# A change to a kernel

A Trainium2 kernel in raw Bass. Each change is traced through the code before it is run; then its result is given, and at the end why.

## The inputs

From the reference program:

~~~python
kernel_name = 'mk_gnn_resnorm_d4_gnn_r16_a645b5'
~~~

The reference program's inputs, by name, type and shape:

~~~text
x: float32 [3125, 64]
src: int32 [100000]
dst: int32 [100000]
edge_attr_4: float32 [100000, 4]
edge_type_9: int32 [100000]
node_vec: float32 [3125]
L0_gnn_Wq: float32 [64, 64]
L0_gnn_bq: float32 [64]
L0_gnn_Wk: float32 [64, 64]
L0_gnn_bk: float32 [64]
L0_gnn_Wv: float32 [64, 64]
L0_gnn_bv: float32 [64]
L0_gnn_Wo: float32 [64, 64]
L0_gnn_bo: float32 [64]
L0_gnn_Wf: float32 [64, 64]
L0_gnn_bf: float32 [64]
L0_gnn_gamma: float32 [64]
L0_gnn_beta: float32 [64]
L1_gnn_W: float32 [64, 64]
L1_gnn_We: float32 [3, 64]
L1_gnn_be: float32 [64]
L1_gnn_Wpre: float32 [192, 64]
L1_gnn_bpre: float32 [64]
L1_gnn_Wpost: float32 [832, 64]
L1_gnn_bpost: float32 [64]
L1_gnn_Wih: float32 [64, 192]
L1_gnn_bih: float32 [192]
L1_gnn_Whh: float32 [64, 192]
L1_gnn_bhh: float32 [192]
L2_gnn_W1a: float32 [64, 128]
L2_gnn_b1a: float32 [128]
L2_gnn_W1b: float32 [128, 128]
L2_gnn_b1b: float32 [128]
L2_gnn_W2a: float32 [128, 128]
L2_gnn_b2a: float32 [128]
L2_gnn_W2b: float32 [128, 128]
L2_gnn_b2b: float32 [128]
L2_gnn_Wlin: float32 [128, 64]
L2_gnn_blin: float32 [64]
L3_gnn_weights: float32 [3, 18, 64, 64]
L3_gnn_biases: float32 [3, 18, 64]
~~~

## The kernel

This version passes the check below. Parts that the changes do not touch are left out, as marked.

~~~python
from contextlib import ExitStack, nullcontext
import concourse.bass as bass
from concourse import mybir
F32 = mybir.dt.float32
BF16 = mybir.dt.bfloat16
I32 = mybir.dt.int32
I16 = mybir.dt.int16
U8 = mybir.dt.uint8
ALU = mybir.AluOpType
ACT = mybir.ActivationFunctionType
X_AXIS = mybir.AxisListType.X
P = 128
N, E, C, R = 3125, 100000, 64, 9
NB = 25
NP = NB * P
# ... lines 16 to 20 left out
ROW = 125
NROW = E // ROW
# ... lines 23 to 26 left out
GW = 512
# ... lines 28 to 35 left out
GROUPS = [list(range(g, min(g + 4, NB))) for g in range(0, NB, 4)]
BIASED = 7
PAIRS = [list(range(g, min(g + 2, NB))) for g in range(0, NB, 2)]
def build(nc, a, out):
    dram = lambda name, shape, dt=F32: nc.dram_tensor(name, shape, dt, kind="Internal").ap()
# ... lines 41 to 51 left out
    b_tab = dram("b_tab", [NP, C])
# ... lines 53 to 56 left out
    with ExitStack() as ctx:
        sb = lambda name, shape, dt=F32: ctx.enter_context(nc.sbuf_tensor(name, shape, dt))
        sem = lambda name: ctx.enter_context(nc.semaphore(name))
# ... lines 60 to 83 left out
        earlier = at(25150, P, NB, NB)
# ... lines 85 to 93 left out
        ownR = at(7296, P, NB, 3 * C)
# ... lines 95 to 110 left out
        mpR = at(22100, P, NB, C)
        sR = at(23700, P, NB, C)
# ... lines 113 to 128 left out
        T1 = sb("T1", [P, NP])
        T2 = sb("T2", [P, NP])
        prodL3 = [at(14400, P, 2 * R * C), T1[:, 13 * P:13 * P + 2 * R * C]]
        acc2 = T2[:, 1024:1024 + NB * C].rearrange("p (b c) -> p b c", c=C)
        ring2 = lambda k, gi, n: T2[:, 1024 * k + GW * (gi % 2):1024 * k + GW * (gi % 2) + P * n]
        xN = sb("xN", [P, NB, C])
        x1R = sb("x1R", [P, NB, C])
# ... lines 136 to 170 left out
        part = at(24000, ROW, NROW)
# ... lines 172 to 215 left out
        Wabm = sb("Wabm", [C + 1, 3 * C])
# ... lines 217 to 233 left out
        tp = ctx.enter_context(nc.psum_tensor("tp", [P, 2, 512], F32))
        mm = ctx.enter_context(nc.psum_tensor("mm", [P, 2, 512], F32))
        l3 = ctx.enter_context(nc.psum_tensor("l3", [P, 3, 512], F32))
        hist = ctx.enter_context(nc.psum_tensor("hist", [P, 512], F32))
# ... lines 238 to 248 left out
        tp_full, tp_evac = sem("tp_full"), sem("tp_evac")
        mm_full, mm_evac = sem("mm_full"), sem("mm_evac")
        act_q, act_r = sem("act_q"), sem("act_r")
        stage_out = [sem(f"stage_out{k}") for k in range(NSTAGE)]
        stage_ready, we_spread = sem("stage_ready"), sem("we_spread")
        own_in = sem("own_in")
# ... lines 255 to 260 stand in the diff
        hist_in, hist_oh, hist_mm, hist_done, hist_out = (
            sem(n) for n in ("hist_in", "hist_oh", "hist_mm", "hist_done", "hist_out"))
        cnt_in = sem("cnt_in")
        l3_full, l3_used, final_done, final_out = (sem(n) for n in ("l3_full", "l3_used", "final_done", "final_out"))
        ones_back = sem("ones_back")
        lin_biased = sem("lin_biased")
        bias_clear, rel_in, rel_sorted = sem("bias_clear"), sem("rel_in"), sem("rel_sorted")
        cntT_full, cntT_ready, bias_full, bias_ready, resid_ready = (
            sem(n) for n in ("cntT_full", "cntT_ready", "bias_full", "bias_ready", "resid_ready"))
        l3_usedA, counts_ready, prod_summed = sem("l3_usedA"), sem("counts_ready"), sem("prod_summed")
# ... lines 271 to 275 left out
        a_copied = sem("a_copied")
# ... lines 277 to 279 left out
        at_full, at_ready, at_out = sem("at_full"), sem("at_ready"), sem("at_out")
        at_in = [sem(f"at_in{k}") for k in range(5)]
        parts_ready, conv_full, conv_evac = sem("parts_ready"), sem("conv_full"), sem("conv_evac")
# ... lines 283 to 310 left out
        NCONST = 13
        NW = 41
# ... lines 313 to 319 stand in the diff
        CHUNK_PAIRS = [PAIRS[0:4], PAIRS[4:8], PAIRS[8:]]
        MM_AGG = [MM_MLP[0] - 20 + k for k in (0, 2, 8)]
        MM_GRU = [MM_MLP[0] - 20 + k for k in (4, 11, 15)]
# ... lines 323 to 328 left out
        before_m, behind_m, same, same2 = (at(20000 + EP * k, EP, EP) for k in range(4))
# ... lines 330 to 333 left out
        hsrc_q = at(20250, ROW, NROW, dt=I32)
        WMAX = 64 * (NB - 1) + 32 + SLOTS
# ... lines 336 to 342 stand in the diff
        a_un3 = a_un[:, 0:6 * GW].rearrange("p (k h c) -> p h k c", h=2, c=GW)
        pack_sb = T1[:, NP // 2:NP // 2 + GW].bitcast(I32)
        even_sb = T1[:, NP // 2 + GW:NP // 2 + 2 * GW].bitcast(I32)
        odd_sb = T1[:, NP // 2 + 2 * GW:NP // 2 + 3 * GW].bitcast(I32)
# ... lines 347 to 350 left out
        S = lambda k: small[:, k, :]
# ... lines 352 to 357 left out
        def _(sp):
            dma = sp.dma_start
            row = lambda v: v.rearrange("(a n) -> a n", a=1)
            dma(dst_sb, a["dst"].rearrange("(p n) -> p n", p=EP)).then_inc(edges_in, 16)
            dst_rows = a["dst"].rearrange("(p n) -> p n", p=EP)
            dma(dst_next[0:EP - 1], dst_rows[1:, 0:1], allow_slow_non_contiguous=True).then_inc(edges_in, 16)
            dma(dst_next[EP - 1:], dst_rows[EP - 1:, EW - 1:]).then_inc(edges_in, 16)
            dma(src_sb, a["src"].rearrange("(p n) -> p n", p=EP)).then_inc(edges_in, 16)
            dma(typ_sb, a["edge_type_9"].rearrange("(p n) -> p n", p=EP)).then_inc(edges_in, 16)
            dma(attr_sb, a["edge_attr_4"].rearrange("(p n) c -> p n c", p=EP)).then_inc(edges_in, 16)
            sp.wait_ge(pads_clear, 1)
            dma(xN[0:NV], a["x"].rearrange("(p b) c -> p b c", b=NB)).then_inc(x_in, 16)
            dma(nv[0:NV], a["node_vec"].rearrange("(p b) -> p b", b=NB)).then_inc(x_in, 16)
            sp.wait_ge(unsorted_known, 1)
            flag = sp.value_load(unsorted[0:1, 0:1], min_val=0, max_val=1)
            with sp.If(flag > 0):
                with sp.Fori(0, EP // 2) as i:
                    for u in range(2):
                        sp.wait_ge(chunk_used, 2 * i + u + 1)
                        dma(chunk[u], dst_rows[bass.ds(2 * i + u, 1)].to_broadcast([P, EW])).then_inc(chunk_in[u], 16)
                sp.wait_ge(counts_done, 1)
                dma(ptr_tab.rearrange("(p b) -> p b", b=NB), S(START_)).then_inc(ptr_set, 16)
                sp.wait_ge(sort_out, 48 * EW)
                dma(dst_sb, sorted_dst.rearrange("(p n) a -> p (n a)", p=EP)).then_inc(resorted, 16)
                dma(rec_sb, sorted_rec.rearrange("(p n) c -> p n c", p=EP)).then_inc(resorted, 16)
            sp.wait_ge(dst_final, 1)
            dma(dst_tab.rearrange("(p n) -> p n", p=EP), dst_sb).then_inc(dst_out, 16)
            sp.wait_ge(tmin_cast, 1)
            dma(tmin_tab.rearrange("(p n) -> p n", p=EP), tmin_small).then_inc(tmin_out, 16)
            sp.wait_ge(tmin_out, 16)
            dma(tminB, row(tmin_tab).to_broadcast([P, NROW])).then_inc(tmin_in, 16)
            sp.wait_ge(rec_built, 1)
            dma(rec_tab[0:E, :].rearrange("(p n) c -> p n c", p=EP), rec_sb).then_inc(rec_out, 16)
            dma(rec_tab[E:, :].rearrange("(a n) c -> a (n c)", a=1), zrow[:].bitcast(I32)).then_inc(rec_out, 16)
            kv_rows = kv_tab.rearrange("(p b) c -> p b c", b=NB)
            for k, pair in enumerate(PAIRS):
                s, b = k % NSTAGE, slice(pair[0], pair[-1] + 1)
                sp.wait_ge(stage_ready, k + 1)
                dma(kv_rows[:, b, 0:2 * C], stage[:, s, 0:len(pair)]).then_inc(stage_out[s], 16)
            sp.wait_ge(plan_done, RANKS)
            dma(hsrc, a["src"].rearrange("(p n) -> p n", p=ROW)).then_inc(hist_in, 16)
            dma(htyp, a["edge_type_9"].rearrange("(p n) -> p n", p=ROW)).then_inc(hist_in, 16)
            sp.wait_ge(plan_done, CODES)
            dma(kv_rows[:, :, 2 * C:], codes[:]).then_inc(codes_out, 16)
            sp.wait_ge(plan_done, WORDS)
            dma(step_tab.rearrange("(p n) -> p n", p=P), tabI[:]).then_inc(steps_out, 16)
            sp.wait_ge(steps_out, 16)
            dma(stepW[:], row(step_tab)).then_inc(steps_in, 16)
            sp.wait_ge(info_out, 16 * NB)
            own_rows = own_tab.rearrange("(p b) c -> p b c", b=NB)
            dma(infoR[:].bitcast(F32), own_rows[:, :, 3 * C:]).then_inc(info_in, 16)
            dma(ownR, own_rows[:, :, 0:3 * C]).then_inc(own_in, 16)
# ... lines 410 to 419 stand in the diff
                dma(lin[u][:, 0], lin_rows(i, u)[:, 0:SLOTS]).then_inc(index_in[u], 16)
            def load_attrs(i, u):
                dma(lin[u][:, 1:].rearrange("p k s -> p (k s)"), lin_rows(i, u)[:, SLOTS:]).then_inc(attrs_in[u], 16)
            pairs = sp.value_load(totI[0:1, 0:1], min_val=HI + 1, max_val=STEPS // 2 - 8)
            for u in range(2):
                sp.wait_ge(lin_out[u], 16 * (pairs + 1))
# ... lines 426 to 431 stand in the diff
                load_index(i + 1, u)
                sp.wait_ge(hmin_ready, 2 * i + u + 2)
                load_attrs(i + 1, u)
            with aligned(sp, 0, HI) as i:
                sp.wait_ge(pack_split, i + 1)
                dma(pack_sb, at_pack[bass.ds(i, 1)].rearrange("a p n -> (a p) n")).then_inc(pack_in, 16)
# ... lines 438 to 442 left out
            sp.wait_ge(hist_done, 1)
            dma(cnt_tab.rearrange("(p b) c -> p b c", b=NB),
                histo[:].rearrange("p (b c) -> p b c", c=R)).then_inc(hist_out, 16)
            sp.wait_ge(at_stored, 16 * (NB + 1))
            sp.wait_ge(sums_done, AGG)
            big = sp.value_load(totI[0:1, 2:3], min_val=0, max_val=1)
            with sp.If(big < 1):
                for s in range(2 * NB):
                    if s == FIRST:
                        sp.wait_ge(x_done, X2)
                    if s >= 5:
                        sp.wait_ge(conv_full, s - 4)
                    dma(atL[s % 5], at_tab[s % NB]).then_inc(at_in[s % 5], 16)
        @block.gpsimd
        def _(pool):
# ... lines 458 to 514 left out
            pool.drain()
            pool.affine_select(out=Wslots[:], in_=Wslots[:], compare_op=ALU.is_ge, fill=0.0, base=2,
                               pattern=[[3, SLOTS], [0, C]], channel_multiplier=-1).then_inc(w_diag, 1)
            pool.memset(rel_bias[:], 0.0).then_inc(bias_clear, 1)
# ... lines 519 to 521 left out
            for k in range(NSTAGE):
                pool.wait_ge(stage_out[k], 16 * len(PAIRS[k::NSTAGE]))
# ... lines 524 to 543 left out
                                gather(buf[u][:, s], table, rec[u][:, s, 0:1]).then_inc(L.rows_landed[u], 16)
                pool.wait_ge(L.rec_landed[0], 16 * (pairs + 1))
                pool.sem_inc(pool_steps, 1)
# ... lines 547 to 553 stand in the diff
                pool.reg_mov(listed[u], 0)
            def gather_rows(g, u, turn, done, first=False):
                word = pool.value_load(stepW[0:1, bass.ds(g, 1)], min_val=0, max_val=WMAX)
                left = word & 31
                pool.reg_add(listed[u], listed[u], pool.snap(left * 16))
                pool.wait_ge(index_in[u], 16 * turn)
                pool.wait_ge(LOOP1.free, done)
                pool.sem_inc(pool_steps, 1)
                for s in range(SLOTS):
# ... lines 563 to 565 left out
                    with (pool.If(left >= s + 1) if s else nullcontext()):
                        gather(G1[u][:, s], b_tab, row_of[u][:, s:s + 1]).then_inc(LOOP1.rows_landed[u], 16)
# ... lines 568 to 572 left out
            pool.wait_ge(x_done, X2)
            big = pool.value_load(totI[0:1, 2:3], min_val=0, max_val=1)
            with pool.If(big > 0):
# ... lines 576 to 579 left out
                pool.wait_ge(tp_evac, TP_H1)
# ... lines 581 to 607 left out
        def _(pe):
            ring = {"tp": 0, "mm": 0}
            def transpose_group(aps):
                k = ring["tp"]
                if k >= 2:
                    pe.wait_ge(tp_evac, k - 1)
                for j, ap in enumerate(aps):
                    last = pe.transpose(tp[0:ap.shape[1], k % 2, j * P:(j + 1) * P], ap, ident[:])
                last.then_inc(tp_full, 1)
                ring["tp"] = k + 1
            def transpose_all(src, w=None):
                for g in GROUPS:
                    transpose_group([src(b) for b in g])
                pe.wait_ge(tp_evac, ring["tp"])
            def product_group(parts):
                k = ring["mm"]
                if k >= 2:
                    pe.wait_ge(mm_evac, k - 1)
                for rows, cols, terms in parts:
                    for t, (l, r) in enumerate(terms):
                        last = pe.matmul(mm[0:rows, k % 2, cols[0]:cols[1]], l, r,
                                         start=(t == 0), stop=(t == len(terms) - 1))
                last.then_inc(mm_full, 1)
                ring["mm"] = k + 1
            cols = lambda b: slice(b * P, (b + 1) * P)
# ... lines 633 to 699 left out
            pe.drain().then_inc(at_full, 1)
            pairs = pe.value_load(totI[0:1, 0:1], min_val=HI + 1, max_val=STEPS // 2 - 8)
            def step0(i, u, with_hist):
                if True:
# ... lines 704 to 707 left out
                    with pe.If(new > 0):
                        pe.wait_ge(a_copied, finished(word))
# ... lines 710 to 723 left out
            pe.wait_ge(ohA_ready, 2 * pairs + 1)
            count_slots(onehotA).then_inc(ohA_summed, 1)
# ... lines 726 to 746 stand in the diff
                          start=True, stop=True).then_inc(attrsT_full, 1)
                pe.wait_ge(attrsT_ready, 2 * i + u + 1)
                pe.wait_ge(h_ready, 2 * i + u + 1)
                for j in range(2):
                    last = pe.matmul(mm[:, j, :], eaT[u], Wslots[:, 8 * j:8 * j + 8].rearrange("p s c -> p (s c)"),
# ... lines 752 to 755 left out
            pe.wait_ge(mm_evac, ring["mm"])
# ... lines 757 to 765 left out
            pe.matmul(l3[:, 2, 0:1], ones[:], totF[:, 0:1], start=True, stop=True).then_inc(edges_known, 1)
# ... lines 767 to 771 left out
            def mix_sums(c):
                pe.wait_ge(tp_evac, ring["tp"])
                pe.wait_ge(mm_evac, ring["mm"])
                lo = CHUNKS[c][0][0]
# ... lines 776 to 784 left out
            def gate_products(c):
                pe.wait_ge(tp_evac, ring["tp"])
                pe.wait_ge(mm_evac, ring["mm"])
                for pair in CHUNK_PAIRS[c]:
                    parts = []
# ... lines 790 to 814 left out
            def conv_terms(c, b, lo, hi):
                parts = parts3 if c else parts2
# ... lines 817 to 829 left out
            def first_a(gi):
                pe.wait_ge(tp_evac, zT[gi])
                product_group([(P, (0, P * len(GROUPS[gi])), [(W1a[:], T1[0:C, span(GROUPS[gi])])])])
            def first_b(gi):
                pe.wait_ge(mm_evac, MM_MLP[0] + 2 * gi + 1)
                n = len(GROUPS[gi])
                product_group([(P, (0, P * n), [(W1b[:], ring2(0, gi, n))])])
            def first_h(gi):
                pe.wait_ge(mm_evac, MM_MLP[0] + 2 * gi + 2)
                transpose_group([hT[:, cols(b)] for b in GROUPS[gi]])
            def second_z(gi):
                pe.wait_ge(z_done, NG + gi + 1)
                pe.wait_ge(tp_evac, ring["tp"])
                for j, b in enumerate(GROUPS[gi]):
                    last = pe.transpose(tp[:, 0, j * P:(j + 1) * P], h1R[:, b], ident[:])
                last.then_inc(tp_full, 1)
                ring["tp"] += 1
                zT[gi] = ring["tp"]
            def second_a(gi):
                pe.wait_ge(tp_evac, zT[gi])
# ... lines 850 to 857 stand in the diff
            def second_lin(gi):
                pe.wait_ge(mm_evac, MM_MLP[1] + 3 * gi + 2)
                n = len(GROUPS[gi])
                h2 = ring2(2, gi, n)
                product_group([(P, (C * j, C * (j + 1)), [(h2[:, cols(j)], Wlin[:])]) for j in range(n)])
            def third_x(gi):
                pe.wait_ge(x_done, X2 + gi + 1)
                pe.wait_ge(tp_evac, ring["tp"])
                for j, b in enumerate(GROUPS[gi][::2]):
                    n = min(2, NB - b)
                    last = pe.transpose(tp[0:C * n, 0, j * P:(j + 1) * P],
                                        x1R[:, b:b + n].rearrange("p b c -> p (b c)"), ident[:])
                last.then_inc(tp_full, 1)
                ring["tp"] += 1
                hTs[gi] = ring["tp"]
            def bias_terms():
                w = 2 * R
                pe.wait_ge(counts_ready, 1)
                for q in range(4):
                    lo, hi = BIASED * q, min(BIASED * (q + 1), NB)
# ... lines 878 to 880 left out
            def bias_products():
# ... lines 882 to 884 left out
                for q in range(4):
# ... lines 886 to 888 left out
                    pe.matmul(l3[:, q % 3, 0:C * n], cntT[0:w * n, q * P:(q + 1) * P],
                              rel_bias[0:w * n, 0:n].rearrange("p b c -> p (b c)"), start=True, stop=True).then_inc(
                        bias_full, 1)
            def relations(p, turn):
                if turn == 0 and p % 2 == 0:
                    pe.wait_ge(tp_evac, hTs[p // 2])
# ... lines 895 to 912 stand in the diff
                if conv:
                    pe.wait_ge(parts_ready, 2)
# ... lines 915 to 958 left out
                for s in range(NB):
                    tail = conv and s > 0
                    if tail:
                        if s == 1:
                            pe.wait_ge(tp_evac, TP_H1)
# ... lines 964 to 979 left out
                    for gi, g in enumerate(GROUPS):
# ... lines 981 to 984 left out
                        if s == g[-1] + 4:
                            third_x(gi)
                    if b >= 0:
                        relations(b // 2, 2 * (b % 2))
                second_z(NG - 1)
                second_b(NG - 2)
                relations(8, 1)
# ... lines 992 to 1005 stand in the diff
                        relations(p, turn)
            big = pe.value_load(totI[0:1, 2:3], min_val=0, max_val=1)
# ... lines 1008 to 1014 left out
        def _(act):
            row = lambda v: v.rearrange("(a n) -> a n", a=1)
            ring = {"tp": 0, "mm": 0, "q": 0}
            def copy_transposed(dst, n, width):
                k = ring["tp"]
                act.wait_ge(tp_full, k + 1)
                act.activation(dst, tp[0:width, k % 2, 0:n], ACT.Copy).then_inc(tp_evac, 1)
# ... lines 1022 to 1029 left out
            def w(dst, src):
                nonlocal n
                act.dma_start(dst, src).then_inc(w_in, 16)
# ... lines 1033 to 1077 left out
            act.drain().then_inc(at_ready, 1)
            act.drain().then_inc(at_out, 16)
            pairs = act.value_load(totI[0:1, 0:1], min_val=HI + 1, max_val=STEPS // 2 - 8)
            with aligned(act, 0, pairs) as i:
                for u in range(2):
# ... lines 1083 to 1094 left out
                    for j in range(0, 4, 2):
                        for k in range(2):
                            act.activation(distance[k], colI, ACT.Abs, bias=negcode[u][:, j + k:j + k + 1])
                        act.drain()
# ... lines 1099 to 1102 left out
                        if j == 0:
                            act.drain()
# ... lines 1105 to 1109 left out
            copy_tiles(NB)
            copy_all(T1, C)
            def std(lo=0, hi=NB):
# ... lines 1113 to 1127 stand in the diff
            first, second = ((half[0][0], half[-1][-1] + 1) for half in HALVES)
# ... lines 1129 to 1143 stand in the diff
                act.wait_ge(at_stored, 16 * (i + 1))
                sums = lambda k: edge_sums[:, k, bass.ds(i, 1)]
                act.activation(a_un3[:, 0], digits_of(even_sb)[:, 0:3], ACT.Copy, accum_out=sums(0))
                act.activation(a_un3[:, 1], digits_of(odd_sb)[:, 0:3], ACT.Copy, accum_out=sums(1))
                act.activation(a_un[:, 6 * GW:], digits_of(top_sb)[:, 0], ACT.Copy, accum_out=sums(2))
                act.drain().then_inc(pack_cast, 1)
                act.dma_start(at_tab[bass.ds(i, 1)].rearrange("a p n -> (a p) n"), a_un).then_inc(at_stored, 16)
            def step1(i, u, with_unpack):
                if True:
                    act.wait_ge(attrsT_full, 2 * i + u + 1)
                    act.activation(eaT[u], tp[0:3 * SLOTS, u, 0:P], ACT.Copy).then_inc(attrsT_ready, 1)
# ... lines 1155 to 1162 left out
            act.wait_ge(bias_clear, 1)
# ... lines 1164 to 1175 left out
            def chunk_std(c):
                lo, hi = CHUNKS[c][0][0], CHUNKS[c][-1][-1] + 1
                asked()
                act.activation(agg[:, lo:hi, 3], accS2[:, lo:hi], ACT.Sqrt, bias=epsb[:]).then_inc(act_r, 1)
            def copy_sums(c):
                lo = CHUNKS[c][0][0]
# ... lines 1182 to 1187 left out
            def take_gates(c, first, last):
                lo = CHUNKS[c][0][0]
                for k in range(first, last):
                    pair = CHUNK_PAIRS[c][k]
                    bank = MM_GRU[c] + k
# ... lines 1193 to 1222 left out
            def relu(gi, k, dst, n, bias):
                act.wait_ge(mm_full, k + 1)
                act.activation(dst, mm[:, k % 2, 0:n], ACT.Relu, bias=bcol[:, bias:bias + 1]).then_inc(mm_evac, 1)
# ... lines 1226 to 1250 left out
            def copy_single(dst, n, width):
                act.wait_ge(tp_full, ring["tp"] + 1)
                act.activation(dst, tp[0:width, 0, 0:n], ACT.Copy).then_inc(tp_evac, 1)
                ring["tp"] += 1
            act.wait_ge(counts_ready, 1)
            def scale_terms(b):
                p, side = b // 2, b % 2
                act.wait_ge(l3_full, relation_done(p, 0))
                if b >= 2:
                    act.wait_ge(prod_summed, b - 1)
# ... lines 1261 to 1267 stand in the diff
                lo, hi = BIASED * q, min(BIASED * (q + 1), NB)
                act.wait_ge(bias_full, q + 1)
# ... lines 1270 to 1278 stand in the diff
                    act.activation(cntT[:, 0:3 * P], l3[0:BIASED * 2 * R, 2, 0:3 * P], ACT.Copy)
                    act.activation(cntT[0:rows, 3 * P:], l3[0:rows, 2, 3 * P:], ACT.Copy)
                    act.drain().then_inc(cntT_ready, 1)
                    for q in range(4):
                        take_bias(q)
                for gi, g in enumerate(GROUPS):
# ... lines 1285 to 1287 left out
                    if s == g[-1] + 1:
                        copy_single(ring2(0, gi, n), P * n, P)
                        relu(gi, MM_MLP[1] + 3 * gi, ring2(1, gi, n), P * n, 2)
                    if s == g[-1] + 4:
                        copy_single(T1[:, g[0] * C:g[0] * C + 2 * P], 2 * P, P)
                b = s - LAG
# ... lines 1294 to 1309 stand in the diff
            std(16, 20)
            copy_single(T1[0:C, 12 * P:13 * P], P, C)
            for b in range(22, NB):
                scale_terms(b)
            std(20, 24)
            std(24, 25)
        @block.vector
        def _(dve):
            ring = {"mm": 0, "q": 0, "stage": 0}
            tt, ts, stt, red_ = dve.tensor_tensor, dve.tensor_scalar, dve.scalar_tensor_tensor, dve.tensor_reduce
            d = dve.drain
            def mm_take(fn):
                k = ring["mm"]
# ... lines 1323 to 1331 stand in the diff
            dve.memset(T1[C:C + 1], 1.0)
            dve.memset(Wabm[C:C + 1, 0:2 * C], 0.0)
# ... lines 1334 to 1441 left out
            for n_pair, pair in enumerate(PAIRS):
# ... lines 1443 to 1450 left out
                bank = mm[:, k % 2].rearrange("p (b c) -> p b c", c=4 * C)[:, 0:n]
# ... lines 1452 to 1456 left out
            dve.tensor_copy(edgeB[:].rearrange("p a c -> p (a c)"), mm[:, ring["mm"] % 2, 0:4 * C])
            dve.tensor_copy(Wabm[C:C + 1, 0:C], mm[C:C + 1, ring["mm"] % 2, 0:C])
            dve.tensor_copy(Wslots[:], bm(mm[0:3 * SLOTS, ring["mm"] % 2, 5 * C:6 * C], SLOTS)).then_inc(w_spread, 1)
# ... lines 1460 to 1680 left out
            def type_hots(n, g, t, u):
                dve.wait_ge(hist_mm, g + 1)
                cols = bass.ds(t, 8)
# ... lines 1684 to 1733 left out
                for u in range(2):
                    step0(i, u, True)
            with aligned(dve, HI, pairs) as i:
# ... lines 1737 to 1747 stand in the diff
                d()
                ts(mu, mu, 1.0 / C, None, op0=ALU.mult)
                d()
                tt(dst, src, bc(mu, C), ALU.subtract)
                d()
# ... lines 1753 to 1759 stand in the diff
                d()
            zp = small[:, ZP_:ZP_ + 4, :].rearrange("p a b -> p (a b)").rearrange("p (b h) -> p b h", h=HEADS)
            ts(zp, accV[:, :, C:], 1.0, None, op0=ALU.add)
# ... lines 1763 to 1790 stand in the diff
            ts(S(LOGD_), S(DEGR_), 1.0, None, op0=ALU.max)
            dve.reciprocal(lsum[:, 0:1], lsum[:, 1:2])
# ... lines 1793 to 1800 left out
            dve.wait_ge(mm_evac, ring["mm"])
# ... lines 1802 to 1811 left out
            def add_step(g, u):
                blk = block_in(before)
                parts = ((hh[u], accS, ALU.add, red[:, 0:2 * C]), (hmax[u], accMx, ALU.max, red[:, 2 * C:3 * C]),
# ... lines 1815 to 1866 left out
            def range_of(c):
                lo, hi = CHUNKS[c][0][0], CHUNKS[c][-1][-1] + 1
# ... lines 1869 to 1884 left out
            def out_of(c):
                s, n = range_of(c)
                for k, g in enumerate(CHUNKS[c]):
                    bank = MM_AGG[c] + k
# ... lines 1889 to 1966 left out
            def conv_sum(c, b, acc, w):
                dve.wait_ge(conv_full, NB * c + b + 1)
                red_(acc[:, b], conv_banks[c][b % len(conv_banks[c])][:, 0:3 * w].rearrange("p (k c) -> p c k", k=3),
                     X_AXIS, ALU.add).then_inc(conv_evac, 1)
            def split_h1(gi):
                g = GROUPS[gi]
                s = slice(g[0], g[-1] + 1)
                dve.wait_ge(tp_evac, TP_H1 - 2 * NG + (2 * gi + 2 if gi < NG - 2 else NG + gi + 1))
# ... lines 1975 to 1987 left out
            def third_x(gi):
                g = GROUPS[gi]
                s, n, k = slice(g[0], g[-1] + 1), len(g), MM_MLP[1] + 3 * gi + 2 + (gi == NG - 2)
                if gi == NG - 2:
                    dve.wait_ge(mm_evac, k)
                if gi == 0:
                    dve.wait_ge(lin_biased, 1)
                dve.wait_ge(mm_full, k + 1)
                tt(sR[:, s], xN[:, s], mm[:, k % 2, 0:C * n].rearrange("p (b c) -> p b c", c=C), ALU.add).then_inc(
                    mm_evac, 1)
                d()
                layernorm(x1R, sR, g[0], g[-1] + 1, scr3)
                d().then_inc(x_done, 1)
            def relation_terms(p, turn):
                for side in range(min(2, NB - 2 * p)):
                    b, r = 2 * p + side, SIXTH[turn]
                    if b >= 2:
# ... lines 2005 to 2011 stand in the diff
                for side in range(min(2, NB - 2 * p)):
                    b = 2 * p + side
                    dve.wait_ge(l3_usedA, b + 1)
                    red_(sumL3[:, b], prodL3[side].rearrange("p (c r) -> p c r", c=C), X_AXIS, ALU.add).then_inc(
                        prod_summed, 1)
            def finish(lo, hi):
                d()
                dve.wait_ge(resid_ready, lo // 4 + 1)
                tt(sumL3[:, lo:hi], sumL3[:, lo:hi], relb[:, lo:hi], ALU.add)
                d()
                layernorm(sumL3, sumL3, lo, hi, scr3)
                d().then_inc(final_done, 1)
            def layers(conv):
# ... lines 2025 to 2040 left out
                else:
                    dve.wait_ge(tp_evac, TP_H1)
                    sum_loop(LOOP3, G3, acc3, 2 * C)
                count_all()
                for s in range(NB):
# ... lines 2046 to 2050 left out
                    for gi, g in enumerate(GROUPS):
                        if s == g[-1]:
                            d()
                            w = slice(g[0], s + 1)
                            tt(h1R[:, w], h1R[:, w], acc3[:, w], ALU.add)
                            d().then_inc(z_done, 1)
                        if s == g[-1] + 3:
                            third_x(gi)
# ... lines 2059 to 2071 stand in the diff
                finish(16, 20)
                for p in (10, 11, 12):
                    relation_terms(p, 1)
# ... lines 2075 to 2107 left out
~~~

## The check

Each version is built for the chip and then run in the instruction-level simulator with its race detector on. The run must end, and the outputs must be finite and agree with the reference within bounds. A version can fail by a data race, a semaphore race, a deadlock, NaN or inf, wrong values, a read of memory that it has not written, or a refusal by the build. The simulator fills memory that was never written with NaN and refuses most reads of bytes that still belong to an earlier tile.

## Change 1, to the kernel above

~~~diff
--- before.py
+++ after.py
@@ -255,6 +255,7 @@
         x_done, X1A, X1, X2, X3 = sem("x_done"), 1, 2, 3, 4
         sums_done, WV, AGG, OUT = sem("sums_done"), 1, 2, 5
         ab_done = sem("ab_done")
+        h_summed, feats_added = sem("h_summed"), sem("feats_added")
         b_out, x2_out, h1_out = sem("b_out"), sem("x2_out"), sem("h1_out")
         z_done = sem("z_done")
         edge_full = sem("edge_full")
@@ -313,7 +314,9 @@
         TP_H1 = 8 * len(GROUPS) + 1
         HALVES = [GROUPS[0:3], GROUPS[3:]]
         W1T = T2[0:C, 1100:1100 + C]
-        MM_MLP = [2 + 2 * len(GROUPS) + 3 * len(PAIRS), 2 + 4 * len(GROUPS) + 3 * len(PAIRS)]
+        B_PARTS = [list(range(0, 8)), list(range(8, 12)), list(range(12, 20)), list(range(20, NB))]
+        MM_AB = len(B_PARTS) + len(GROUPS)
+        MM_MLP = [2 + 2 * len(GROUPS) + 2 * len(PAIRS) + MM_AB, 2 + 4 * len(GROUPS) + 2 * len(PAIRS) + MM_AB]
         NG = len(GROUPS)
         LAG = 8
         CHUNKS = [GROUPS[0:2], GROUPS[2:4], GROUPS[4:]]
@@ -336,7 +339,19 @@
         finished = lambda word: nc.s_assert_within(word >> 6, 1, NB - 1)
         SIXTH = (12, 0, 6)
         relation_done = lambda p, turn: 6 * p + 2 * turn + 2 if 2 * p + 1 < NB else 6 * p + turn + 1
-        rel_banks = [l3[:, 0], l3[:, 1], l3[:, 2]]
+        rel_banks = [l3[:, 0], l3[:, 1], l3[:, 2], hist[:], tp[:, 1]]
+        LATE = 9
+        bank_of, user_in_front = {}, {}
+        in_bank = {}
+        for p in range((NB + 1) // 2):
+            for turn in range(3):
+                for side in range(min(2, NB - 2 * p)):
+                    n = 2 * turn + side
+                    k = n % 3 if p < LATE else (6 * (p - LATE) + (n if 2 * p + 1 < NB else turn)) % 5
+                    bank_of[p, turn, side], user_in_front[p, turn, side] = k, in_bank.get(k)
+                    in_bank[k] = (p, turn, side)
+        scaled_by_act = lambda p, side: 2 * p + side + 1
+        scaled_by_dve = lambda p, turn, side: 4 * p + 2 * (turn - 1) + side + 1 if 2 * p + 1 < NB else 4 * p + turn
         conv_banks = [[l3[:, 0], l3[:, 1], l3[:, 2], hist[:]], [hist[:], tp[:, 1]]]
         distance = [T1[:, GW * k:GW * (k + 1)] for k in range(2)]
         a_un = T1[:, 0:NP // 2].bitcast(BF16)
@@ -410,10 +425,6 @@
             for b in range(NB):
                 sp.wait_ge(at_ready, b + 2)
                 dma(at_pack[b], atS).then_inc(at_out, 16)
-            b_rows = b_tab.rearrange("(p b) c -> p b c", b=NB)
-            for k, pair in enumerate(PAIRS):
-                sp.wait_ge(ab_done, k + 1)
-                dma(b_rows[:, pair[0]:pair[-1] + 1], sR[:, pair[0]:pair[-1] + 1]).then_inc(b_out, 16)
             def lin_rows(i, u):
                 return lin_tab[u][bass.ds(i, 1)].rearrange("a p n -> (a p) n")
             def load_index(i, u):
@@ -426,6 +437,10 @@
             for u in range(2):
                 load_index(0, u)
                 load_attrs(0, u)
+            b_rows = b_tab.rearrange("(p b) c -> p b c", b=NB)
+            for k, part in enumerate(B_PARTS):
+                sp.wait_ge(ab_done, k + 1)
+                dma(b_rows[:, part[0]:part[-1] + 1], sR[:, part[0]:part[-1] + 1]).then_inc(b_out, 16)
             sp.wait_ge(at_out, 16 * (NB + 1))
             def load_step(i, u):
                 sp.wait_ge(index_used, 2 * i + u + 1)
@@ -547,7 +562,15 @@
             pool.wait_ge(steps_in, 16)
             pool.wait_ge(codes_out, 16)
             gather_loop(LOOP0, G, kv_tab)
-            pool.wait_ge(b_out, 16 * len(PAIRS))
+            pool.wait_ge(bias_clear, 1)
+            pool.wait_ge(a_copied, NB)
+            pool.memset(T1[C:C + 1], 1.0).then_inc(ones_back, 1)
+            for k, half in enumerate(HALVES):
+                w = slice(half[0][0], half[-1][-1] + 1)
+                pool.wait_ge(h_summed, k + 1)
+                pool.tensor_tensor(ownR[:, w, 2 * C:], ownR[:, w, 2 * C:], ownR[:, w, C:2 * C], ALU.add).then_inc(
+                    feats_added, 1)
+            pool.wait_ge(b_out, 16 * len(B_PARTS))
             pairs = pool.value_load(totI[0:1, 0:1], min_val=HI + 1, max_val=STEPS // 2 - 8)
             listed = [pool.alloc_register(f"rows_listed{u}") for u in range(2)]
             for u in range(2):
@@ -726,21 +749,30 @@
             transpose_counts(NB)
             pe.wait_ge(at_ready, NB + 1)
             pe.wait_ge(sums_done, WV)
-            transpose_all(lambda b: sR[:, b])
-            pe.wait_ge(ones_back, 1)
-            for g in GROUPS:
+            def attended(g, copied):
+                pe.wait_ge(tp_evac, copied)
                 product_group([(P, (C * j, C * (j + 1)), [(T1[0:C + 1, cols(b)], Wo[:])])
                                for j, b in enumerate(g)])
+            for gi, g in enumerate(GROUPS):
+                transpose_group([sR[:, b] for b in g])
+                if gi == 1:
+                    pe.wait_ge(ones_back, 1)
+                if gi:
+                    attended(GROUPS[gi - 1], ring["tp"] - 1)
+            attended(GROUPS[-1], ring["tp"])
             pe.wait_ge(mm_evac, ring["mm"])
-            for half, done in zip(HALVES, (X1A, X1)):
+            a_and_root = Wabm[:].rearrange("k (t c) -> k t c", c=C)[:, 0:3:2]
+            for half, done, parts in zip(HALVES, (X1A, X1), (B_PARTS[0:2], B_PARTS[2:])):
                 pe.wait_ge(x_done, done)
                 for g in half:
                     transpose_group([x1R[:, b] for b in g])
                 pe.wait_ge(tp_evac, ring["tp"])
-                for pair in PAIRS:
-                    if half[0][0] <= pair[0] <= half[-1][-1]:
-                        product_group([(P, (4 * C * j, 4 * C * j + 3 * C), [(T2[0:C + 1, cols(b)], Wabm[:])])
-                                       for j, b in enumerate(pair)])
+                for part in parts:
+                    product_group([(P, (C * j, C * (j + 1)), [(T2[0:C + 1, cols(b)], Wabm[:, C:2 * C])])
+                                   for j, b in enumerate(part)])
+                for g in half:
+                    product_group([(P, (2 * C * j, 2 * C * (j + 1)), [(T2[0:C + 1, cols(b)], a_and_root)])
+                                   for j, b in enumerate(g)])
             def step1(i, u, with_hist):
                 pe.wait_ge(attrs_in[u], 16 * (i + 1))
                 pe.matmul(tp[0:3 * SLOTS, u, 0:P], eam[u].rearrange("p s k -> p (s k)"), ident[:],
@@ -850,8 +882,6 @@
                 n = len(GROUPS[gi])
                 product_group([(P, (0, P * n), [(W2a[:], ring2(0, gi, n))])])
             def second_b(gi):
-                if gi:
-                    pe.wait_ge(x_done, X2 + gi)
                 pe.wait_ge(mm_evac, MM_MLP[1] + 3 * gi + 1)
                 n = len(GROUPS[gi])
                 product_group([(P, (0, P * n), [(W2b[:], ring2(1, gi, n))])])
@@ -895,18 +925,15 @@
                 if p == 0 and turn == 0:
                     pe.wait_ge(bias_ready, 4)
                     pe.wait_ge(rel_sorted, 1)
-                if turn == 0 and p:
-                    pe.wait_ge(l3_used, 4 * p - 1)
-                if turn == 1:
-                    pe.wait_ge(l3_usedA, 2 * p + 1)
-                    if p:
-                        pe.wait_ge(l3_used, 4 * p)
-                if turn == 2:
-                    pe.wait_ge(l3_used, 4 * p + 1)
-                    pe.wait_ge(l3_usedA, min(2 * p + 2, NB))
+                for side in range(min(2, NB - 2 * p)):
+                    user = user_in_front[p, turn, side]
+                    if user and user[1]:
+                        pe.wait_ge(l3_used, scaled_by_dve(*user))
+                    elif user:
+                        pe.wait_ge(l3_usedA, scaled_by_act(user[0], user[2]))
                 for side in range(min(2, NB - 2 * p)):
                     rows = slice(C * side, C * (side + 1))
-                    pe.matmul(rel_banks[(2 * turn + side) % 3][:, 0:6 * C], T1[rows, cols(p)],
+                    pe.matmul(rel_banks[bank_of[p, turn, side]][:, 0:6 * C], T1[rows, cols(p)],
                               Wsixths[rows, SIXTH[turn] // 6].rearrange("k n r -> k (n r)"),
                               start=True, stop=True).then_inc(l3_full, 1)
             def layers(conv):
@@ -992,14 +1019,15 @@
                 second_a(NG - 1)
                 relations(8, 2)
                 second_lin(NG - 2)
+                if conv:
+                    pe.wait_ge(conv_evac, 2 * NB)
                 for turn in range(3):
                     relations(9, turn)
+                second_b(NG - 1)
                 third_x(NG - 2)
-                second_b(NG - 1)
-                relations(10, 0)
                 second_lin(NG - 1)
-                relations(10, 1)
-                relations(10, 2)
+                for turn in range(3):
+                    relations(10, turn)
                 third_x(NG - 1)
                 for p in (11, 12):
                     for turn in range(3):
@@ -1113,15 +1141,23 @@
                 asked()
                 act.activation(S(STD_)[:, lo:hi], S(VAR_)[:, lo:hi], ACT.Sqrt, bias=epsb[:], scale=1.0 / C).then_inc(
                     act_r, 1)
-            def take_pair(k):
-                pair = PAIRS[k]
-                bank = 2 + len(PAIRS) + len(GROUPS) + k
-                s = slice(pair[0], pair[-1] + 1)
-                v = mm[:, bank % 2].rearrange("p (b c) -> p b c", c=4 * C)[:, 0:len(pair)]
+            MM_A = 2 + len(PAIRS) + len(GROUPS)
+            def take_b(k):
+                part = B_PARTS[k]
+                bank = MM_A + k + (3 if k >= 2 else 0)
+                s = slice(part[0], part[-1] + 1)
                 act.wait_ge(mm_full, bank + 1)
-                act.activation(sR[:, s], v[:, :, C:2 * C], ACT.Copy).then_inc(ab_done, 1)
+                act.activation(sR[:, s].rearrange("p b c -> p (b c)"), mm[:, bank % 2, 0:C * len(part)],
+                               ACT.Copy).then_inc(mm_evac, 1)
+                act.drain().then_inc(ab_done, 1)
+            def take_a(gi):
+                g = GROUPS[gi]
+                bank = MM_A + gi + (2 if gi < 3 else 4)
+                s = slice(g[0], g[-1] + 1)
+                v = mm[:, bank % 2].rearrange("p (b c) -> p b c", c=2 * C)[:, 0:len(g)]
+                act.wait_ge(mm_full, bank + 1)
                 act.activation(aR[:, s], v[:, :, 0:C], ACT.Copy)
-                act.activation(mpR[:, s], v[:, :, 2 * C:3 * C], ACT.Copy).then_inc(mm_evac, 1)
+                act.activation(mpR[:, s], v[:, :, C:], ACT.Copy).then_inc(mm_evac, 1)
             def copy_half(half):
                 for g in half:
                     copy_transposed(T2[0:C, g[0] * P:(g[-1] + 1) * P], P * len(g), C)
@@ -1129,15 +1165,18 @@
             std(*first)
             std(*first)
             copy_half(HALVES[0])
-            for k in range(4):
-                take_pair(k)
             std(*second)
-            for k in range(4, 6):
-                take_pair(k)
+            for k in range(2):
+                take_b(k)
+            for gi in range(2):
+                take_a(gi)
             std(*second)
+            take_a(2)
             copy_half(HALVES[1])
-            for k in range(6, len(PAIRS)):
-                take_pair(k)
+            for k in range(2, 4):
+                take_b(k)
+            for gi in range(3, NG):
+                take_a(gi)
             pairs = act.value_load(totI[0:1, 0:1], min_val=HI + 1, max_val=STEPS // 2 - 8)
             def unpack(i):
                 act.wait_ge(pack_split, i + 2)
@@ -1261,7 +1300,7 @@
                 for k in range(6):
                     r = SIXTH[0] + k
                     last = act.activation(prodL3[side].rearrange("p (c r) -> p c r", c=C)[:, :, r],
-                                          rel_banks[side][:, 0:6 * C].rearrange("p (c r) -> p c r", c=C)[:, :, k],
+                                          rel_banks[bank_of[p, 0, side]][:, 0:6 * C].rearrange("p (c r) -> p c r", c=C)[:, :, k],
                                           ACT.Copy, scale=cntR[:, b].rearrange("p a r -> p (a r)")[:, r:r + 1])
                 last.then_inc(l3_usedA, 1)
             def take_bias(q):
@@ -1270,9 +1309,6 @@
                 act.activation(relb[:, lo:hi].rearrange("p b c -> p (b c)"), l3[:, q % 3, 0:C * (hi - lo)],
                                ACT.Copy).then_inc(bias_ready, 1)
             for s in range(NB):
-                for gi, g in enumerate(GROUPS):
-                    if s == g[-1] + 3:
-                        std(g[0], g[-1] + 1)
                 if s == 4:
                     act.wait_ge(cntT_full, 1)
                     rows = 2 * R * (NB - 3 * BIASED)
@@ -1294,16 +1330,21 @@
                 if b >= 0 and b % 2 == 0:
                     scale_terms(b)
                     scale_terms(b + 1)
-                    if b - 1 in [g[-1] for g in GROUPS]:
+                for gi, g in enumerate(GROUPS):
+                    if s == g[-1] + 3:
+                        std(g[0], g[-1] + 1)
+                if b >= 0 and b % 2 == 0:
+                    if b - 1 in [g[-1] for g in GROUPS] and b < 16:
                         std(b - 4, b)
             copy_single(ring2(0, NG - 1, 1), P, P)
             relu(NG - 2, MM_MLP[1] + 3 * NG - 5, ring2(2, NG - 2, 4), 4 * P, 3)
             relu(NG - 1, MM_MLP[1] + 3 * NG - 4, ring2(1, NG - 1, 1), P, 2)
             scale_terms(18)
             scale_terms(19)
+            relu(NG - 1, MM_MLP[1] + 3 * NG - 2, ring2(2, NG - 1, 1), P, 3)
             std(20, 24)
             copy_single(T1[:, 10 * P:12 * P], 2 * P, P)
-            relu(NG - 1, MM_MLP[1] + 3 * NG - 2, ring2(2, NG - 1, 1), P, 3)
+            std(12, 16)
             scale_terms(20)
             scale_terms(21)
             std(24, 25)
@@ -1323,9 +1364,11 @@
                 dve.wait_ge(mm_full, k + 1)
                 fn(mm[:, k % 2]).then_inc(mm_evac, 1)
                 ring["mm"] = k + 1
-            def ask(ins):
+            def ask(ins, meanwhile=None):
                 ins.then_inc(act_q, 1)
                 ring["q"] += 1
+                if meanwhile:
+                    meanwhile()
                 dve.wait_ge(act_r, ring["q"])
             dve.memset(xN[96:P], 0.0)
             dve.memset(nv[96:P], 0.0)
@@ -1737,11 +1780,9 @@
                 for u in range(2):
                     step0(i, u, False)
             dve.wait_ge(LOOP0.rec_landed[0], 16 * (pairs + 1))
-            dve.wait_ge(at_full, NB + 1)
-            dve.wait_ge(at_out, 16 * (NB + 1))
             flat3 = lambda ap: ap.rearrange("p b c -> p (b c)")
             scr = prod.rearrange("p s c -> p (s c)")[:, 0:NB * C].rearrange("p (b c) -> p b c", c=C)
-            def layernorm(dst, src, lo=0, hi=NB, tmp=scr):
+            def layernorm(dst, src, lo=0, hi=NB, tmp=scr, meanwhile=None):
                 dst, src, tmp = dst[:, lo:hi], src[:, lo:hi], tmp[:, 0:hi - lo]
                 mu, var, std = (S(k)[:, lo:hi] for k in (MU_, VAR_, STD_))
                 red_(mu, src, X_AXIS, ALU.add)
@@ -1753,7 +1794,7 @@
                 tt(tmp, dst, dst, ALU.mult)
                 d()
                 red_(var, tmp, X_AXIS, ALU.add)
-                ask(d())
+                ask(d(), meanwhile)
                 dve.reciprocal(std, std)
                 d()
                 tt(dst, dst, bc(std, C), ALU.mult)
@@ -1763,28 +1804,37 @@
             d()
             dve.reciprocal(zp, zp)
             d()
+            dve.wait_ge(at_full, NB + 1)
+            dve.wait_ge(at_out, 16 * (NB + 1))
             tt(sR.rearrange("p b (h c) -> p b h c", h=HEADS), accV[:, :, 0:C].rearrange("p b (h c) -> p b h c", h=HEADS),
                zp.unsqueeze(3).to_broadcast([P, NB, HEADS, HD]), ALU.mult).then_inc(sums_done, 1)
-            dve.memset(T1[C:C + 1], 1.0).then_inc(ones_back, 1)
             own = lambda k: ownR[:, :, k * C:(k + 1) * C]
-            for half, done in zip(HALVES, (X1A, X1)):
+            def take_sums(g):
+                n = len(g)
+                mm_take(lambda bank: tt(own(1)[:, g[0]:g[-1] + 1], own(1)[:, g[0]:g[-1] + 1],
+                                        bank[:, 0:C * n].rearrange("p (b c) -> p b c", c=C), ALU.add))
+            def take_some():
+                take_sums(GROUPS[3])
+                take_sums(GROUPS[4])
+            def take_rest():
+                take_sums(GROUPS[5])
+                take_sums(GROUPS[6])
+                d().then_inc(h_summed, 1)
+            for g in HALVES[0]:
+                take_sums(g)
+            d().then_inc(h_summed, 1)
+            for k, half in enumerate(HALVES):
                 lo, hi = half[0][0], half[-1][-1] + 1
                 w = slice(lo, hi)
-                for g in half:
-                    n = len(g)
-                    mm_take(lambda bank: tt(own(1)[:, g[0]:g[-1] + 1], own(1)[:, g[0]:g[-1] + 1],
-                                            bank[:, 0:C * n].rearrange("p (b c) -> p b c", c=C), ALU.add))
-                d()
-                layernorm(x1R[:], own(1), lo, hi)
+                layernorm(x1R[:], own(1), lo, hi, meanwhile=None if k else take_some)
                 tt(x1R[:, w], x1R[:, w], bm(rowsB[:, 0], hi - lo), ALU.mult)
                 d()
-                tt(x1R[:, w], x1R[:, w], own(1)[:, w], ALU.add)
-                d()
+                dve.wait_ge(feats_added, k + 1)
                 tt(x1R[:, w], x1R[:, w], own(2)[:, w], ALU.add)
                 d()
-                layernorm(x1R[:], x1R[:], lo, hi)
+                layernorm(x1R[:], x1R[:], lo, hi, meanwhile=None if k else take_rest)
                 d().then_inc(x_done, 1)
-            ring["mm"] += len(PAIRS)
+            ring["mm"] += MM_AB
             rowH = xN[:]
             begin_loop(LOOP1, windows=False)
             ts(S(HAS_), S(DEGR_), 0.0, None, op0=ALU.is_gt)
@@ -2005,7 +2055,7 @@
                         dve.wait_ge(prod_summed, b - 1)
                     dve.wait_ge(l3_full, relation_done(p, turn))
                     tt(prodL3[side].rearrange("p (c r) -> p c r", c=C)[:, :, r:r + 6],
-                       rel_banks[(2 * turn + side) % 3][:, 0:6 * C].rearrange("p (c r) -> p c r", c=C),
+                       rel_banks[bank_of[p, turn, side]][:, 0:6 * C].rearrange("p (c r) -> p c r", c=C),
                        bm(cnts[:, b, r:r + 6], C), ALU.mult).then_inc(l3_used, 1)
             def relation_sums(p):
                 d()
@@ -2059,13 +2109,14 @@
                     if b >= 0 and b % 2:
                         relation_terms(b // 2, 2)
                         relation_sums(b // 2)
-                    if b >= 2 and b % 2 == 0 and b - 1 in [g[-1] for g in GROUPS]:
+                    if 2 <= b < 16 and b % 2 == 0 and b - 1 in [g[-1] for g in GROUPS]:
                         finish(b - 4, b)
                 relation_terms(8, 1)
                 relation_terms(8, 2)
                 relation_sums(8)
+                third_x(NG - 2)
+                finish(12, 16)
                 relation_terms(9, 1)
-                third_x(NG - 2)
                 relation_terms(9, 2)
                 relation_sums(9)
                 third_x(NG - 1)
~~~

### Trace

1. Hunks, in order:
- New semaphores `h_summed` and `feats_added`.
- `B_PARTS`, `MM_AB`, `MM_MLP`: indices of the `mm` ring.
- `rel_banks` grows to five PSUM banks (adds `hist`, `tp[:,1]`), with tables `bank_of`, `user_in_front` and two count functions.
- SP: `b_rows` stores go from 13 pairs to 4 parts and move behind the first lin loads.
- Pool: memset of `T1[C:C+1]`, two adds in `ownR`, new `b_out` total.
- PE: attention groups pipelined; b and a/root products split; a wait leaves `second_b`; `relations` waits come from the table; tail reordered with a `conv_evac` wait.
- ACT: `take_b`, `take_a`, std and relu reordered.
- DVE: `meanwhile`, moved `at_full`/`at_out` waits, tail reordered, `finish(12, 16)` later.

2. Ring numbers. 4 parts + 7 groups give `MM_AB` = 11. Groups before it: 2 + 13 + 7 = 22 = `MM_A`. PE issues b0,b1 (22,23), a0-a2 (24-26), b2,b3 (27,28), a3-a6 (29-32). `take_b`: 22, 23, then 22+2+3 = 27, 28. `take_a`: gi 0 gives 24, gi 2 gives 26, gi 3 gives 29, gi 6 gives 32. `MM_MLP[0]` = 2+14+26+11 = 53, and 53-20 = 33 is the next free index, so `MM_AGG` stays aligned. DVE adds `MM_AB`. ACT's consumption order equals PE's, and PE first waits `mm_evac` 22. The numbering holds.

3. Widths and operands. The largest part is 8 blocks, 8·64 = 512 fp32, exactly one bank; an a-group is 4·128 = 512. The Trainium skill's page on PSUM allows 512 fp32 per bank. `a_and_root` is a [65,2,64] view with element step 128 across the middle dim, streaming 128 columns into a 128-column output. Partitions stay in dim 0. Whether the builder objects to a 3-D moving operand against a 2-D output is not shown; the element counts agree.

4. Does `meanwhile` deadlock? DVE takes groups 0-2, increments `h_summed`, asks for std, then takes 3 and 4 before `act_r`. ACT reaches std only after copying all seven transposes. PE transposes group 6 after `attended(GROUPS[4])`, whose ring index 19 waits `mm_evac` 18, meaning group 2 is consumed: done before the ask. Then ACT answers. `take_rest` takes 5 and 6, which need 3 and 4 consumed. Total seven, so `mm_evac` reaches 22, and x_done follows. No cycle.

5. Features. Pool adds own(1) into own(2) for the half after `h_summed`, which sits on a drain. DVE meanwhile only reads that half of own(1), and writes blocks 12-24 while Pool reads 0-11. DVE waits `feats_added` k+1 before reading own(2). The sum of the three terms is unchanged. `own_in` lies behind DVE's earlier use of own(1), so `h_summed` carries it to Pool.

6. Row 64 of `T1`. DVE used to set it after `at_full`/`at_out`; Pool now waits `a_copied` NB. One earlier writer is ACT's `distance`, columns 0-1023, read within ACT's loop. `copy_all(T1, C)` touches rows 0-63 only. PE's `finished(word)` runs to NB-1 before the last block, consistent with NB copies in all, and those copies follow the counts built from those distances. The code incrementing `a_copied` and the place of the copied tile are left out, so this stays unconfirmed. PE waits `ones_back` before the first `attended`. The moved DVE waits still precede the `sR` write; in between only `small` is written.

7. SP order. `load_index(0,u)` now runs before `ab_done`. `lin_out[u]` at 16·(pairs+1) precedes it and covers the stores of lin. The placement of `lin` is left out. The b stores depend on nothing behind them, and four DMAs give 64, matching `16 * len(B_PARTS)`. ACT drains before `ab_done`.

8. Relation banks. For p < 9, n % 3 equals the old mapping. Table waits for p=1: turn 0 banks 0, 1 give DVE counts 2 and 3, the old 4p-1 = 3. Turn 2: ACT 2p+2, DVE 4p+1, as before. p=9: banks 0,1,2,3,4,0; p=10: 1,2,3,4,0,1; p=12: 3,4,0. DVE count at p=12: 49, 50; ACT 25. These match program order of `relation_terms` and `scale_terms`.

9. Do `hist` and `tp[:,1]` still have readers? With conv, PE waits `conv_evac` 2·NB = 50; SP's `conv_full, s - 4` for s up to 49 confirms fifty convs, and DVE's last belongs to s=24, before its tail. Late transposes use `tp[:, 0]`; `copy_single` reads bank 0 too. Earlier uses of bank 1 close with `second_z`'s `tp_evac, ring["tp"]`.

10. Tail, with M = `MM_MLP[1]`: b5 = M+16, a6 = M+17, lin5 = M+18, b6 = M+19, lin6 = M+20.
- PE relations(9,0) waits DVE 34, 35; (9,1) 36; (9,2) ACT 19, from `scale_terms(18)`, which needs `prod_summed` 17, given by `relation_sums(8)`.
- `second_b(6)` waits `mm_evac` M+19: DVE's `third_x(5)` increments it before its ask.
- ACT then does relu M+19, then std(20,24), which answers.
- PE `third_x(5)` and `copy_single` follow, then std(12,16) answers `finish(12,16)`.
- scale 20 and 21 need relations(10,0) (ACT 20, DVE 37) and `prod_summed` 20, all before DVE asks in `third_x(6)`; std(24,25) comes next. The std order agrees throughout.

11. In the loop, std for `third_x` falls behind `scale_terms` at s = 10, 14, 18, 22. Those need relations(p,0), waiting on DVE's terms of p-1, and `prod_summed` up to 2p, both from s-1. DVE's `third_x` has neither behind it. `finish` std falls at s = 12, 16, 20 on both sides; 16 is skipped on both.

12. The removed `x_done` wait in `second_b`: `mm_evac` M+3gi+1 already demands both a(gi) and lin(gi-1) consumed, the full total outstanding, so no partial mix meets it. Nothing written by `second_b` is read by `third_x(gi-1)` afterwards.

13. Forecast: no fault follows from the printed lines. The riskiest new access is Pool's write to `T1[C:C+1]`, held by `pool.wait_ge(a_copied, NB)` and released by `ones_back`; the strided `a_and_root` operand and the early lin loads come next. A pass is expected.

Verdict before the run: it passes the check (chance of passing: 77 in 100).

### Result

The version passed the check. It also gave the right result on a Trainium2 chip.

## Why change 1 passed

A near version failed with a data race:

~~~text
RaceCondition: Serialization hazard (Pool instruction with Q7 core 4 writing SBUF partitions 64-79 then Pool instruction with Q7 core 0 writing SBUF partitions 64-79): the earlier instruction is Pool instruction #51 and engine Pool is only synchronized with Pool instructions through #49 when the current instruction issues; two Q7 cores both reading, or both writing, the same 16 SBUF partitions at the same time can corrupt data and hang the Pool engine (seen on trn2 hardware). Make the Pool engine wait for the earlier instruction's completion before it issues the current one.
Earlier instruction:
[cut]
~~~

From that version to this one:

~~~diff
--- before.py
+++ after.py
@@ -563,4 +563,5 @@
             pool.wait_ge(codes_out, 16)
             gather_loop(LOOP0, G, kv_tab)
+            pool.wait_ge(bias_clear, 1)
             pool.wait_ge(a_copied, NB)
             pool.memset(T1[C:C + 1], 1.0).then_inc(ones_back, 1)
~~~

The change moves the ones row from DVE's `dve.memset(T1[C:C + 1], 1.0)` to Pool's `pool.memset(T1[C:C + 1], 1.0)`. That operand starts at partition 64, so Q7 core 0 serves partitions 64-79. An earlier Pool write starting at partition 0 has core 4 on the same partitions.

The near version's message names this pattern: core 4, then core 0, both writing partitions 64-79. Pool instruction #51 is likely `pool.memset(rel_bias[:], 0.0).then_inc(bias_clear, 1)`; the part of the message shown does not name it and the shape of `rel_bias` is left out. The only differing line is `pool.wait_ge(bias_clear, 1)`, which makes Pool wait for that instruction's completion. `pool.wait_ge(a_copied, NB)` stood in the near version too and left Pool synchronized only through #49.

The rule is the message's: two Q7 cores must not write the same 16 partitions at once. The Trainium skill's GPSIMD page adds that consecutive Pool instructions are no barrier between the cores.

The next Pool instruction, the add into `ownR`, is ordered behind the memset through other engines: `ones_back` gates PE's first `attended`, DVE's `take_sums` consumes those products, and only then comes `h_summed`.

The trace in hindsight. The outcome was reached without the deciding line. Step 13 named the right access, but "held by `pool.wait_ge(a_copied, NB)`" is false as the closure: the near version had that wait and still raced, and `pool.wait_ge(bias_clear, 1)` closes it. Step 6 tested the row against ACT, DVE and PE but not against earlier Pool writes, and step 1's Pool line omits the added wait.

The counts of steps 2, 4, 8, 10 and 11 recount correctly. Steps 3, 6 and 7 left the 3-D `a_and_root` operand, the increments of `a_copied` and the placement of `lin` open; the run and the chip's right result show no fault there.

To carry over. When a Pool compute instruction whose operand starts at a nonzero partition is added, work out which Q7 core serves each 16 partitions in it and in the earlier Pool instructions, and find the wait that makes Pool itself see their completion.
